# A change to a kernel

A Trainium2 kernel in raw Bass. Each change is traced through the code before it is run; then its result is given, and at the end why.

## The inputs

From the reference program:

~~~python
kernel_name = 'mk_metaformer_d2_conv_nchw128_r2_aad092'
~~~

The reference program's inputs, by name, type and shape:

~~~text
x: float32 [8, 64, 64, 64]
L0_conv_kernel_base: complex64 [513, 64, 64]
L0_ffn_router_w: float32 [64, 8]
L0_ffn_router_b: float32 [8]
L0_ffn_expert_w: float32 [8, 64, 64]
L0_ffn_expert_b: float32 [8, 64]
L1_conv_kernels: float32 [64, 1, 29, 29]
L1_ffn_router_w: float32 [64, 8]
L1_ffn_router_b: float32 [8]
L1_ffn_expert_w: float32 [8, 64, 64]
L1_ffn_expert_b: float32 [8, 64]
~~~

## The kernel

This version passes the check below. Parts that the changes do not touch are left out, as marked.

~~~python
# ... lines 1 to 4 stand in the diff
F32 = mybir.dt.float32
F16 = mybir.dt.float16
I32 = mybir.dt.int32
ALU = mybir.AluOpType
ACT = mybir.ActivationFunctionType
AX = mybir.AxisListType
B, C, H, W = 8, 64, 64, 64
P = 128
MODES = 32
NF = MODES // 2 + 1
NJ = 2 * NF
HI, WI = 8, 16
HB, WB = H // HI, W // WI
NT = HB * WB * B
BO, BP, B2 = 2, 2, 2
BH, BQ = 2, 4
KS = 29
NE = 8
# ... lines 23 to 27 left out
WINDOW = 1834
CENTRE = 31 * PITCH + 23
TAP_SCALE = 256.0
def spectral_constants():
    f = np.arange(NF)
    n = np.arange(64)
    ang = 2 * np.pi * np.outer(n, f) / 64
    basis = np.stack([np.cos(ang), np.sin(ang)], -1)
    basis[:, 0, 1] = 0.0
    basis[np.abs(basis) < 1e-12] = 0.0
    gain = np.where((f >= 1) & (f < NF - 1), 2.0, 1.0)
# ... lines 39 to 49 stand in the diff
    def halves(m):
        m = m.reshape(P, -1)
        high = m.astype(np.float16)
        return np.concatenate([high, (m - high).astype(np.float16)], 1)
    two = two.reshape(P, 2 * NJ)
    return two.astype(np.float32), halves(two), halves(inv_h), halves(inv_c)
def metaformer(nc, x_chan, x_rows, x_tok, spec_pairs, spec_last, dft, dft16, inv_h, inv_c, ident, ident16,
               experts0, experts1, rank, taps, out):
    ctx = ExitStack()
    with ctx:
        def sb(name, cols, dt=F32):
            return ctx.enter_context(nc.sbuf_tensor(name, [P, cols], dt))
        def sem(name):
            return ctx.enter_context(nc.semaphore(name))
        pair = [ctx.enter_context(nc.psum_tensor(f"pair{i}", [P, 1024], F32)) for i in range(4)]
        bank = [pair[i // 2][:, 512 * (i % 2):512 * (i % 2) + 512] for i in range(8)]
        R1 = sb("R1", NT * C)
        X = sb("X", NT * C)
        R3 = sb("R3", 2 * 64 * P + 8 * P)
        XV = X[:, :].rearrange("p (t c) -> p t c", c=C)
        def f16(region, a, n):
# ... lines 71 to 77 stand in the diff
        o = N1 + N2 + NF * 2 * B
# ... lines 79 to 89 stand in the diff
        k_raw = [R1[:, 8832 + 1088 * i:8832 + 1088 * (i + 1)].rearrange("p (b o) -> p b o", b=17) for i in range(3)]
# ... lines 91 to 97 stand in the diff
        work = sb("work", 1480)
        stat = work[:, 0:384].rearrange("p (g k) -> p g k", k=6)
# ... lines 100 to 102 left out
        wa = work[:, 960:1220].bitcast(F16)
        wb = work[:, 1220:1480].bitcast(F16)
        u = [R3[:, 2048 * i:2048 * (i + 1)].bitcast(F16) for i in range(2)]
        vh = [R3[:, 4096 + 2048 * i:4096 + 2048 * (i + 1)].bitcast(F16) for i in range(2)]
# ... lines 107 to 122 left out
        taps_16 = R1[:, 7680:7680 + TAPS // 2].bitcast(F16)
        taps_dram = nc.dram_tensor("taps_halves", [2, C, P, WINDOW], F16, kind="Internal")
        bands = [R3[:, WINDOW * i:WINDOW * (i + 1)].bitcast(F16).rearrange("p (s n) -> p s n", s=2)
                 for i in range(4)]
        o = 4 * WINDOW
        blocks = [R3[:, o + NBLOCK * P * i:o + NBLOCK * P * (i + 1)].bitcast(F16).rearrange(
            "p (s y x m) -> p s y x m", s=2, y=BY, x=BX) for i in (1, 0)]
        o += 2 * NBLOCK * P
        plane = [R3[:, o + 1024 * i:o + 1024 * (i + 1)] for i in range(2)]
# ... lines 132 to 138 stand in the diff
        dft_in = sem("dft_in")
        rank_in = sem("rank_in")
# ... lines 141 to 151 left out
        h_dft = sem("h_dft")
# ... lines 153 to 155 left out
        room_clear = sem("room_clear")
# ... lines 157 to 164 left out
        last_low = sem("last_low")
        mixed = sem("mixed")
# ... lines 167 to 172 stand in the diff
        inv1_high = sem("inv1_high")
        inv1_low = sem("inv1_low")
# ... lines 175 to 194 left out
        y_used = sem("y_used")
# ... lines 196 to 200 left out
        taps_out = sem("taps_out")
# ... lines 202 to 211 left out
        plane_normed = sem("plane_normed")
        plane_high = sem("plane_high")
        plane_low = sem("plane_low")
# ... lines 215 to 220 left out
        CT = 32
        NCHUNK = NT // CT
        NPAIR = CT // 2
        EC = NE * C
        SCALE = 64.0
        WEIGHT_STEPS = 7
        EW = (NE - 1) * C
# ... lines 228 to 234 left out
        GATE_STEPS = 15
# ... lines 236 to 248 stand in the diff
        PARTS_AT = (0, 1, 1, 3, 3, 4, 5, 7)
        SQUARE_AT, EXP_AT, ROOT_AT = 11, 12, 14
# ... lines 251 to 255 left out
        PW = W // 2
# ... lines 257 to 261 left out
        FIRST_H = 27
# ... lines 263 to 268 stand in the diff
        LAST_AFTER, EDGE_AFTER = 3, 4
        MIX_ORDER = (0, 1, "last", 2, "edge", 3, 4, 5, 6, 7)
        NMIX = len(MIX_ORDER)
# ... lines 272 to 280 left out
        def c_dft_bank(n):
            return bank[n % 8 if n < 24 else n % 4]
        def mixed_count(item):
# ... lines 284 to 294 stand in the diff
            by_vector = sum(low_by_vector(n) for n in range(count))
# ... lines 296 to 310 left out
        def _(sp):
# ... lines 312 to 334 left out
            sp.dma_start(dft16_sb[:, :], dft16).then_inc(const_in, 16)
# ... lines 336 to 341 left out
            sp.dma_start(inv_h_sb[:, :], inv_h).then_inc(const_in, 16)
            sp.dma_start(inv_c_sb[:, :], inv_c).then_inc(const_in, 16)
            sp.dma_start(ident_sb[:, :], ident).then_inc(const_in, 16)
            sp.dma_start(ident16_sb[:, :], ident16).then_inc(const_in, 16)
            for t in range(NSTEP):
# ... lines 347 to 353 left out
                if t == 2:
                    sp.wait_ge(piece_measured, len(UNITS))
                    for i in range(4):
                        n = NT * C // 4
# ... lines 358 to 361 left out
            for r in BLOCKS:
                sp.dma_start(taps_f32[r], taps).then_inc(taps_in, 16)
# ... lines 364 to 370 stand in the diff
            def load_bands(c, i):
                src = bass.AP(taps_dram[:, :, :, :].tensor, c * P * WINDOW,
                              [[WINDOW, P], [C * P * WINDOW, 2], [1, WINDOW]])
                sp.dma_start(bands[i], src).then_inc(bands_in[i], 16)
# ... lines 375 to 395 left out
            store(NT - 8, 4)
            sp.wait_ge(sum_copied, 2 * NOCT * NCHUNK)
            store(NT - 4, 4)
            sp.wait_ge(stored, (2 * NCHUNK + 2) * 16)
        def group_added(eng, g):
            if g in POOLED:
                eng.wait_ge(inv2_read_p, POOLED.index(g) + 1)
            else:
# ... lines 404 to 410 stand in the diff
                pool.tensor_tensor(out_, src, high_, ALU.subtract).then_inc(c_dft_low, 1)
            def unit_root(i, part):
                base = i * PIECE_STEPS
                piece, g0, g1 = UNITS[i]
                at = slice(g0, g1)
# ... lines 416 to 429 left out
                elif part == 2:
                    step(5)
                    pool.tensor_tensor(total, total, minus_half_c.to_broadcast([P, g1 - g0]), ALU.mult)
                    pool.tensor_tensor(t, seed, seed, ALU.mult).then_inc(piece_step, 1)
                    step(6)
                    pool.tensor_tensor(t, t, gap, ALU.mult).then_inc(piece_step, 1)
                elif part == 3:
                    step(7)
                    pool.tensor_tensor(t, t, three_halves.to_broadcast([P, g1 - g0]), ALU.add).then_inc(piece_step, 1)
# ... lines 439 to 441 left out
                    pool.tensor_tensor(root, seed, t, ALU.mult).then_inc(piece_step, 1)
                    step(9)
                    pool.tensor_tensor(shift, total, root, ALU.mult).then_inc(piece_step, 1)
# ... lines 445 to 454 left out
            for n in range(32):
# ... lines 456 to 458 left out
                for part in range(3):
                    if n - part in ROOT_FROM:
                        unit_root(ROOT_FROM[n - part], part)
                if n == 18:
                    pool.wait_ge(c_dft, 16)
                    pool.memset(R1[:, 2304:6656], 0.0).then_inc(zeros_ready, 1)
                if n == 24:
                    pool.wait_ge(c_dft, 20)
# ... lines 467 to 474 stand in the diff
                both = stat[:, 32 * q:32 * q + CT, :]
                total, half_gap, spread = tok_tmp[0], tok_tmp[1], tok_tmp[2]
                pool.wait_ge(stats_ready, n + 1)
                if not (layer == 0 and isinstance(k, int) and k == 0):
# ... lines 479 to 486 left out
            def token_newton(layer, k, q):
# ... lines 488 to 492 left out
                pool.tensor_tensor(t, seed, seed, ALU.mult).then_inc(tok_step, 1)
                pool.wait_ge(tok_step, base + 6)
                pool.tensor_tensor(t, t, minus_half_var, ALU.mult).then_inc(tok_step, 1)
                pool.wait_ge(tok_step, base + 7)
                pool.tensor_tensor(t, t, three_halves.to_broadcast([P, CT]), ALU.add).then_inc(tok_step, 1)
                pool.wait_ge(tok_step, base + 8)
                pool.tensor_tensor(root, seed, t, ALU.mult).then_inc(tok_step, 1)
                pool.wait_ge(tok_step, base + 9)
                pool.tensor_tensor(shift, half_mean, root, ALU.mult).then_inc(tok_step, 1)
            for n, g in enumerate(POOLED):
                pool.wait_ge(inv2_read_s, n + 1)
                xt = X[:, g * B * C:(g + 1) * B * C].rearrange("p (h q c) -> p h q c", h=BH, q=BQ)
                src = staged[n % 2].rearrange("p (q h c) -> p h q c", q=BQ, h=BH)
                pool.tensor_tensor(xt, xt, src, ALU.add).then_inc(inv2_read_p, 1)
# ... lines 507 to 511 left out
            def add_quad(layer, k, g):
                n = (layer * NCHUNK + k) * NQUAD + g
                pr = prods[g % 4]
                pool.wait_ge(y_used, 2 * n + 2)
                pool.tensor_tensor(pr[:, :, 192:384], pr[:, :, 0:192], pr[:, :, 192:384], ALU.add).then_inc(half_ready, 1)
            def add_again(layer, k, g):
# ... lines 518 to 520 left out
                if not (isinstance(k, int) and k == 0 and layer == 0):
# ... lines 522 to 524 left out
            def early_root(part):
                at = slice(0, EARLY)
                stats = stat_all[:, at, :]
                shift, root = plane_shift[:, at], plane_root[:, at]
# ... lines 529 to 535 stand in the diff
                elif part == 1:
                    pool.wait_ge(early_step, 2)
                    pool.tensor_tensor(spread, gap, spread, ALU.add).then_inc(early_step, 1)
                elif part == 2:
                    pool.wait_ge(early_step, 5)
                    pool.tensor_tensor(shift, total, minus_half.to_broadcast([P, EARLY]), ALU.mult)
                    pool.tensor_tensor(t, seed, seed, ALU.mult).then_inc(early_step, 1)
                elif part == 3:
                    pool.wait_ge(early_step, 6)
                    pool.tensor_tensor(t, t, gap, ALU.mult).then_inc(early_step, 1)
                elif part == 4:
                    pool.wait_ge(early_step, 7)
                    pool.tensor_tensor(t, t, three_halves.to_broadcast([P, EARLY]), ALU.add).then_inc(early_step, 1)
                elif part == 5:
                    pool.wait_ge(early_step, 8)
                    pool.tensor_tensor(root, seed, t, ALU.mult).then_inc(early_step, 1)
# ... lines 552 to 565 left out
            def normalise_plane(g, q):
                if not isinstance(g, int) or g >= 2:
                    pool.wait_ge(plane_low, g - 1)
                src = XV[:, :, bass.ds(4 * g, 4)].rearrange("p t c -> p c t")
                dst = plane[q].rearrange("p (c t) -> p c t", c=4)
# ... lines 571 to 578 stand in the diff
                    pool.wait_ge(blocks_ready, C)
                    pool.wait_ge(low_blocks_ready, C)
# ... lines 581 to 599 left out
                    expert_chunk(layer, 2 * m + 2, 0, True)
                for k in range(5, NCHUNK):
# ... lines 602 to 607 stand in the diff
                        normalise_plane(2 * m + 1, 1)
        @block.vector
        def _(dve):
# ... lines 611 to 659 left out
            def stats_part(layer, k, q, i):
                n = layer * NCHUNK + k
                if i == 0 and not (layer == 0 and isinstance(k, int) and k < 2):
                    dve.wait_ge(tok_step, (n - 2) * TOK_STEPS + 1)
                for t in range(4 * i, 4 * i + 4):
                    last = dve.bn_stats(stat[:, 32 * q + t, :], X[:, bass.ds(k * CT * C + t * C, C)])
                if i == 7:
                    last.then_inc(stats_ready, 1)
# ... lines 668 to 706 left out
            def row_low(t, parts=(0, 1)):
                raw, row = k_raw[t % 3], k_row[t % 3]
                for i in parts:
                    r = BLOCKS[i]
                    dve.wait_ge(k_high, 2 * t + i + 1)
                    dve.scalar_tensor_tensor(out=row[r, 1, :, r], in0=raw[r], scalar=SCALE, in1=row[r, 0, :, r],
                                             op0=ALU.mult, op1=ALU.subtract).then_inc(k_low, 1)
# ... lines 714 to 734 left out
            for n in range(4, 16):
                h_dft_low_part(n)
                if n in (8, 11):
# ... lines 738 to 749 stand in the diff
                for i in finished_banks(t):
                    mixed_low_part(i)
                if t + 3 < NSTEP:
                    row_low(t + 3)
                if t == LAST_AFTER:
                    mixed_low_part("last")
                if t == EDGE_AFTER:
                    mixed_low_part("edge")
# ... lines 758 to 765 stand in the diff
                    src = bank[g % 4][:, 256 * w:256 * (w + 1)].rearrange("p (k i) -> p k i", i=HI)
                    last = dve.scalar_tensor_tensor(out=v_columns(g, 1)[:, :, w, :], in0=src, scalar=DOWN2,
                                                    in1=v_columns(g, 0)[:, :, w, :], op0=ALU.mult, op1=ALU.subtract)
                last.then_inc(inv1_low, 1)
                if g % 4 == 3 and g // 4 < WEIGHT_STEPS:
                    weights_part(0, g // 4)
            def low_parts(layer, k, j):
# ... lines 773 to 775 left out
                src = xn[j] if layer and k == 0 else xn_psum
# ... lines 777 to 821 left out
            def weigh_pair(layer, k, q, p):
# ... lines 823 to 825 left out
                if p % 2 == 0 and not (isinstance(k, int) and k == 0 and layer == 0 and p < 8):
                    dve.wait_ge(quarter_ready, (layer * NCHUNK + k) * NQUAD + p // 2 - 3)
                g = gate[q][:, 14 * p:14 * p + 14].rearrange("p (t e) -> p t e", t=2)
                dve.tensor_tensor(pr.rearrange("p t (e c) -> p t e c", c=C),
                                  pair[p % 2][:, :].rearrange("p (t e c) -> p t e c", t=2, c=C)[:, :, 0:NE - 1, :],
                                  g.unsqueeze(3).to_broadcast([P, 2, NE - 1, C]), ALU.mult).then_inc(y_used, 1)
            def expert_chunk(layer, k, q, following, normed, ahead):
                dve.wait_ge(gate_step, (layer * NCHUNK + k + 1) * GATE_STEPS)
# ... lines 834 to 848 stand in the diff
                        continue
                    if following and p in LOW_AT[LOW_AHEAD:]:
                        low_parts(layer, k + 1, LOW_AT.index(p))
                    for i in range(8):
                        if ahead and p == PARTS_AT[i]:
                            stats_part(layer, k + 3, 1 - q, i)
# ... lines 855 to 865 left out
            def taps_low():
                dve.wait_ge(taps_step, 1)
                r = BLOCKS[1]
                dve.scalar_tensor_tensor(out=taps_16[r], in0=taps_f32[r], scalar=TAP_SCALE, in1=taps_16[r],
                                         op0=ALU.mult, op1=ALU.subtract).then_inc(taps_step, 1)
            def plane_stats(lo, hi):
# ... lines 872 to 875 left out
                for t in range(lo, hi):
                    last = dve.bn_stats(stat_all[:, t, :], XV[:, t, :])
# ... lines 878 to 881 left out
            def first_plane(i, lo, hi):
                src = XV[:, :, lo:hi].rearrange("p t c -> p c t")
                dst = plane[0].rearrange("p (c t) -> p c t", c=4)[:, lo:hi, :]
                m = plane_root if i else plane_shift
                m = m.unsqueeze(1).to_broadcast([P, hi - lo, NT])
                if i:
                    dve.wait_ge(first_step, 1 if lo == 0 else 3)
                    last = dve.tensor_tensor(dst, dst, m, ALU.mult)
                else:
                    last = dve.tensor_tensor(dst, src, m, ALU.add)
# ... lines 892 to 954 left out
            def normalise_first(j, i):
                at = slice(8 * j, 8 * j + 8)
                dst = xn[j].rearrange("p (t c) -> p t c", c=C)
                if i == 0:
                    if j == 0:
                        dve.wait_ge(tok_step, (NCHUNK + 1) * TOK_STEPS)
                    last = dve.tensor_tensor(dst, XV[:, at, :], small[1][:, at].unsqueeze(2).to_broadcast([P, 8, C]),
                                             ALU.mult)
                else:
                    dve.wait_ge(tok_normed_v, 2 * j + 1)
                    last = dve.tensor_tensor(dst, dst, small[0][:, at].unsqueeze(2).to_broadcast([P, 8, C]), ALU.add)
                last.then_inc(tok_normed_v, 1)
            dve.wait_ge(x_in, 64)
            for g in range(32):
                if g not in POOLED:
                    dve.wait_ge(inv2, g + 1)
                    xt = X[:, g * B * C:(g + 1) * B * C].rearrange("p (h q c) -> p h q c", h=BH, q=BQ)
                    src = bank[g % 4][:, :].rearrange("p (q h c) -> p h q c", q=BQ, h=BH)
                    dve.tensor_tensor(xt, xt, src, ALU.add).then_inc(inv2_read_v, 1)
# ... lines 974 to 992 left out
            for layer in range(2):
                if layer:
                    for k in range(2):
                        for i in range(8):
                            stats_part(1, k, k, i)
                    for j in range(4):
                        normalise_first(j, 0)
                        normalise_first(j, 1)
# ... lines 1001 to 1007 stand in the diff
                dve.wait_ge(weights_step, (layer + 1) * WEIGHT_STEPS)
# ... lines 1009 to 1022 left out
        def _(act):
# ... lines 1024 to 1028 left out
            def h_dft_high_part(n):
                a0, na = A_GROUPS[n % 4]
                b = n // 4 % 2 * 4 + n // 8 * 2
                act.wait_ge(h_dft, n + 1)
# ... lines 1033 to 1055 left out
            def row_high(t, parts=(0, 1)):
# ... lines 1057 to 1061 left out
                for i in parts:
                    r = BLOCKS[i]
                    act.mul(k_row[t % 3][r, 0, :, r], k_raw[t % 3][r], SCALE).then_inc(k_high, 1)
# ... lines 1065 to 1086 left out
            lo, hi = BLOCKS
            for part, a0, a1, sign in ((lo, 0, 17, 1.0), (hi, 0, 16, -1.0), (hi, 16, 17, 1.0)):
                act.mul(xswap[part, :, a0:a1, 0, :], xf2[part, :, a0:a1, :, NJ - 1], -sign)
# ... lines 1090 to 1098 stand in the diff
                if t + 3 < NSTEP:
                    row_high(t + 3)
                if t == LAST_AFTER:
# ... lines 1102 to 1111 stand in the diff
                act.mul(v_columns(g, 0), bank[g % 4][:, :].rearrange("p (w k i) -> p k w i", w=2, i=HI), DOWN2
                        ).then_inc(inv1_high, 1)
            act.mul(ident_scaled, ident_sb[:, :], SCALE).then_inc(ident_ready, 1)
            def square_gap(layer, k):
                base = (layer * NCHUNK + k) * TOK_STEPS
                act.wait_ge(tok_step, base + 1)
                act.activation(tok_tmp[3], tok_tmp[1], ACT.Square, scale=4.0).then_inc(tok_step, 1)
            def root_seed(layer, k):
                base = (layer * NCHUNK + k) * TOK_STEPS
                act.wait_ge(tok_step, base + 3)
                act.activation(tok_tmp[4], tok_tmp[3], ACT.Identity, bias=minus_half_eps, scale=-0.5 / C)
                act.activation(tok_tmp[5], tok_tmp[3], ACT.Ln, bias=eps, scale=1.0 / C).then_inc(tok_step, 1)
                act.wait_ge(tok_step, base + 4)
                act.activation(tok_tmp[6], tok_tmp[5], ACT.Exp, scale=-0.5).then_inc(tok_step, 1)
            def normalise(layer, k, q, j, tiles=range(8)):
# ... lines 1127 to 1132 left out
                for t in tiles:
                    at = 8 * j + t
                    last = act.activation(xn_psum[:, t * C:(t + 1) * C], X[:, bass.ds(k * CT * C + at * C, C)],
# ... lines 1136 to 1139 left out
                last.then_inc(tok_normed, 1)
# ... lines 1141 to 1151 left out
            def copy_parts(layer, k, q, j):
# ... lines 1153 to 1156 left out
                src = bank[4 + j % 2] if layer and k == 0 else bank[4]
# ... lines 1158 to 1169 left out
            def copy_last(layer, i):
                at = (NT - 8 + 4 * i) * C
                if i == 0:
                    act.wait_ge(last_summed, layer + 1)
                    act.mul(X[:, at:at + 256], bank[7][:, 0:256], 1.0 / SCALE).then_inc(last_copied, 1)
                else:
                    act.wait_ge(summed, (layer + 1) * NCHUNK * NOCT)
                    act.mul(X[:, at:at + 256], bank[5][:, 0:256], 1.0 / SCALE).then_inc(sum_copied, 1)
# ... lines 1178 to 1188 left out
            def taps_high():
                act.wait_ge(taps_in, 32)
                act.mul(taps_16, taps_f32, TAP_SCALE).then_inc(taps_step, 1)
            def start_chunk(layer):
                for p in range(NPAIR):
# ... lines 1194 to 1199 left out
                        k, j = START_NORMS[p - 1]
                        normalise(layer, k, k % 2, j, range(4, 8))
# ... lines 1202 to 1216 stand in the diff
            def expert_chunk(layer, k, q, following, normed, ahead):
                for p in range(NPAIR):
# ... lines 1219 to 1238 left out
            def unpack_low(c, i, j):
                act.wait_ge(bands_in[i], 16 * ((c - i) // 4 + 1) if isinstance(c, int) else 16 * c[1] + 16)
# ... lines 1241 to 1243 left out
                act.copy(block_words(j, 1), band_words(i, 1)).then_inc(low_blocks_ready, 1)
# ... lines 1245 to 1255 left out
            for g in range(32):
                if g in POOLED:
# ... lines 1258 to 1261 left out
                    act.copy(staged[n % 2], bank[g % 4][:, :]).then_inc(inv2_read_s, 1)
# ... lines 1263 to 1275 left out
            for layer in range(2):
                if layer:
# ... lines 1278 to 1285 left out
                    square_gap(1, 1)
                    high_first(3)
                    copy_parts(1, 0, 0, 2)
                    root_seed(1, 1)
# ... lines 1290 to 1296 stand in the diff
                    expert_chunk(layer, 2 * m + 1, 1, True, True, True)
# ... lines 1298 to 1321 left out
        def _(pe):
            def dft_over_c(n):
# ... lines 1324 to 1327 left out
                for j in range(4):
                    mm = pe.matmul(c_dft_bank(n)[:, j * 68:(j + 1) * 68], xb[:, (4 * n + j) * P:(4 * n + j + 1) * P],
                                   dft_sb[:, :], start=True, stop=True)
                mm.then_inc(c_dft, 1)
            def dft_over_h(n):
# ... lines 1333 to 1340 left out
                for j in range(na):
                    k = b2 * NJ + 2 * (a0 + j)
                    for s, t in HALF_PAIRS:
                        mm = pe.matmul(bank[4 + n % 4][:, j * 68:(j + 1) * 68],
# ... lines 1345 to 1347 left out
                mm.then_inc(h_dft, 1)
            pe.wait_ge(dft_in, 16)
            for n in range(32):
                dft_over_c(n)
                if n == FIRST_H:
                    pe.wait_ge(const_in, 5 * 16)
# ... lines 1354 to 1358 left out
            def mix(dst, matrix, x_, first=True, last=True):
                for s, t in HALF_PAIRS:
# ... lines 1361 to 1387 stand in the diff
            for t in range(NSTEP):
                pe.wait_ge(k_low, 2 * t + 2)
                row = k_row[t % 3]
                for i, (a, b) in enumerate(matrices(t)):
                    if a != b:
                        mix(mixed_at(b, a), lambda s: row[:, s, i, :], freq(b, a))
                    mm = mix(mixed_at(a, b), lambda s: row[:, s, i, :], freq(a, b))
                    if b == 15 and a % 2 == 1:
                        mm.then_inc(mixed, 1)
                if t < NSTEP - 1:
                    mm.then_inc(stepped, 1)
                if t == LAST_AFTER:
                    mix_last()
# ... lines 1401 to 1407 stand in the diff
                        pe.wait_ge(turned_read_s, a // 2 - 1)
                    else:
# ... lines 1410 to 1432 stand in the diff
                n = (layer * NCHUNK + k) * 4 + j
# ... lines 1434 to 1437 left out
                out_ = bank[4 + j % 2 if start else 4].bitcast(F16)
                for t in range(8):
                    mm = pe.transpose(out_[:, t * P:(t + 1) * P], parts[j][:, t * P:(t + 1) * P], ident16_sb[:, :])
                mm.then_inc(across, 1)
            def route(layer, k, q, j):
# ... lines 1443 to 1446 left out
                for t in range(8 * j, 8 * j + 8):
                    dst = bank[6][:, t * NE:(t + 1) * NE]
                    pe.matmul(dst, u[q][:, t * P:(t + 1) * P], wa[:, EC:EC + NE], start=True, stop=False)
                    mm = pe.matmul(dst, vh[q][:, t * P:(t + 1) * P], wb[:, EC:EC + NE], start=False, stop=True)
                if j == 3:
                    mm.then_inc(logits_ready, 1)
            def expert_pair(layer, k, q, p):
                n = (layer * NCHUNK + k) * NPAIR + p
                if not (isinstance(k, int) and k == 0 and layer == 0 and p < 2):
                    pe.wait_ge(y_used, n - 1)
                for i in range(2):
                    t = 2 * p + i
                    dst = pair[p % 2][:, i * EC:i * EC + EW]
                    pe.matmul(dst, u[q][:, t * P:(t + 1) * P], wa[:, 0:EW], start=True, stop=False)
                    mm = pe.matmul(dst, vh[q][:, t * P:(t + 1) * P], wb[:, 0:EW], start=False, stop=True)
                mm.then_inc(y_ready, 1)
            def sum_octet(layer, k, q, o):
# ... lines 1464 to 1467 left out
                for i in range(2):
# ... lines 1469 to 1474 left out
                    for t in range(8 * o + 4 * i, 8 * o + 4 * i + 4):
                        dst = bank[7][:, C * (t - 8 * o):C * (t - 8 * o + 1)]
# ... lines 1477 to 1597 left out
    last = kb[f ** 2 + (NF - 1) ** 2].transpose(2, 3, 0, 1)
    dft, dft16, inv_h, inv_c = spectral_constants()
# ... lines 1600 to 1623 left out
~~~

## The check

Each version is built for the chip and then run in the instruction-level simulator with its race detector on. The run must end, and the outputs must be finite and agree with the reference within bounds. A version can fail by a data race, a semaphore race, a deadlock, NaN or inf, wrong values, a read of memory that it has not written, or a refusal by the build. The simulator fills memory that was never written with NaN and refuses most reads of bytes that still belong to an earlier tile.

## Change 1, to the kernel above

~~~diff
--- before.py
+++ after.py
@@ -1,4 +1,5 @@
 from contextlib import ExitStack
+from itertools import product
 import numpy as np
 import concourse.bass as bass
 from concourse import mybir
@@ -39,11 +40,11 @@
     two = np.zeros((2, 64, 2, NJ))
     for i in range(2):
         two[i, :, i, :] = basis.reshape(64, NJ)
-    inv_h = np.zeros((P, 2, BQ, 64))
+    inv_h = np.zeros((2, BQ, NF - 1, BQ, 64))
     inv_c = np.zeros((NF, BH, 2, BH, 64))
     for q in range(BQ):
         for cs in range(2):
-            inv_h[q * NF:(q + 1) * NF, cs, q, :] = (basis[:, :, cs] * gain).T
+            inv_h[cs, q, :, q, :] = (basis[:, :-1, cs] * gain[:-1]).T
     for h in range(BH):
         inv_c[:, h, :, h, :] = (basis * gain[:, None]).transpose(1, 2, 0)
     inv_c = np.concatenate([inv_c.reshape(2 * NJ, -1), np.zeros((P - 2 * NJ, 2 * 64))])
@@ -71,7 +72,7 @@
             return region[:, a:a + n].bitcast(F16)
         xb = R1[:, :]
         xr = X[:, :].rearrange("p (g c) -> p g c", c=C)
-        N1, N2, ND = BO * 2 * NJ * W, NF * NJ * B, 2 * W * 2 * NJ
+        N1, N2, ND, NE4 = BO * 2 * NJ * W, NF * NJ * B, W * 2 * NJ, 2 * W * 2 * BQ
         xf1 = f16(R3, 0, N1).rearrange("p (s o k w) -> p s o k w", s=2, o=BO, w=W)
         xf2 = f16(R3, N1, N2).rearrange("p (s a b k) -> p s a b k", s=2, a=NF, b=B)
         xswap = f16(R3, N1 + N2, NF * 2 * B).rearrange("p (s a i b) -> p s a i b", s=2, a=NF, b=B)
@@ -79,11 +80,15 @@
         last_raw = R3[:, o:o + 18 * P].rearrange("p (b o) -> p b o", b=18)
         o += 18 * P + 32
         scaled = [R3[:, o + 272 * i:o + 272 * (i + 1)] for i in range(4)]
-        z_flat = f16(R3, 0, N2 + 32)
-        z = f16(R3, 0, N2).rearrange("p (s a g f) -> p s a g f", s=2, a=NF, f=NF)
+        NZ = NF * 16 * 16
+        z = f16(R3, 0, NZ).rearrange("p (s a g f) -> p s a g f", s=2, a=NF, f=16)
+        z_edge = f16(R3, NZ, N2 - NZ).rearrange("p (s q i a b) -> p s q i a b", s=2, q=BQ, i=2, a=NF)
         D0 = 7200
         d_flat = f16(R3, D0, ND + 32)
-        d = f16(R3, D0, ND).rearrange("p (s w k) -> p s w k", s=4, w=W)
+        d = f16(R3, D0, ND).rearrange("p (s w k) -> p s w k", s=2, w=W)
+        edges_flat = R3[:, D0 + ND + 32:D0 + ND + 32 + NE4]
+        edges = edges_flat.bitcast(F16).rearrange("p (s w q i) -> p s w q i", s=2, w=W, q=BQ)
+        edge_order = f16(R3, D0 + ND + 32 + NE4, P // 2)
         v = R1[:, :].bitcast(F16).rearrange("p (s q y x j i) -> p s q y x j i", s=2, q=BQ, y=HB, x=WB, i=HI)
         k_last = f16(R1, 0, 18 * P).rearrange("p (s b o) -> p s b o", s=2, b=18)
         k_row = [f16(R1, 2304 + 2176 * i, 2176).rearrange("p (s b o) -> p s b o", s=2, b=17) for i in range(3)]
@@ -91,7 +96,7 @@
         staged = [R3[:, 12288 + 512 * i:12288 + 512 * (i + 1)] for i in range(2)]
         dft_sb = sb("dft_sb", 2 * NJ)
         dft16_sb = sb("dft16_sb", 2 * 2 * NJ, F16)
-        inv_h_sb = sb("inv_h_sb", 2 * 2 * BQ * 64, F16)
+        inv_h_sb = sb("inv_h_sb", 2 * BQ * 64, F16)
         inv_c_sb = sb("inv_c_sb", 2 * BH * 64, F16)
         ident_sb = sb("ident_sb", P)
         ident16_sb = sb("ident16_sb", P, F16)
@@ -132,7 +137,7 @@
         o += 2048
         stat_all = R1[:, 14336:14336 + NT * 6].rearrange("p (t k) -> p t k", k=6)
         plane_shift, plane_root = work[:, 0:NT], work[:, NT:2 * NT]
-        plane_tmp = [R1[:, 5120 + NT * i:5120 + NT * (i + 1)] for i in range(5)]
+        plane_tmp = [R1[:, 8960 + NT * i:8960 + NT * (i + 1)] for i in range(5)]
         high = R1[:, 0:NT * C // 2].bitcast(F16).rearrange("p (c t) -> p c t", c=C)
         low = R1[:, NT * C // 2:NT * C].bitcast(F16).rearrange("p (c t) -> p c t", c=C)
         const_in = sem("const_in")
@@ -167,6 +172,10 @@
         mixed_high = sem("mixed_high")
         mixed_low = sem("mixed_low")
         turned = sem("turned")
+        edges_turned = sem("edges_turned")
+        edges_copied = sem("edges_copied")
+        edges_negated = sem("edges_negated")
+        order_ready = sem("order_ready")
         turned_read_s = sem("turned_read_s")
         turned_read_v = sem("turned_read_v")
         inv1 = sem("inv1")
@@ -236,13 +245,11 @@
         NQUAD = NPAIR // 2
         NOCT = NPAIR // 4
         NORM_AT, LOW_AT, TURN_AT, ROUTE_AT = (4, 8, 12, 0), (6, 10, 14, 2), (9, 13, 1, 5), (0, 1, 3, 7)
-        FIRST_ROUTE = (2, 5, 7, 9)
+        FIRST_ROUTE = (2, 4, 6, 8)
         START_NORMS = {1: (1, 2), 3: (1, 3), 5: (2, 0), 8: (2, 1), 12: (2, 2)}
         START_LOWS = {1: (1, 1), 3: (1, 2), 5: (1, 3), 7: (2, 0), 10: (2, 1), 14: (2, 2)}
         START_TURNS = {0: (1, 0), 3: (1, 1), 5: (1, 2), 7: (1, 3), 9: (2, 0), 13: (2, 1)}
-        START_GATES = {9: (0, 1), 10: (2, 3), 11: (4, 5), 12: (6, 7), 13: (8, 9), 14: (10, 11), 15: (12, 13, 14)}
         START_PARTS = (2, 3, 4, 4, 5, 6, 7, 8)
-        START_EXP = 13
         NORM_AHEAD, LOW_AHEAD, TURN_AHEAD = 3, 3, 2
         SUM_AT, COPY_AT, SUM_LAG = 0, 1, 2
         GATES_AT = {8: (0, 1), 9: (2, 3), 10: (4, 5), 11: (6, 7), 12: (8, 9), 13: (10, 11), 14: (12, 13, 14)}
@@ -263,6 +270,7 @@
         HALF_PAIRS = ((0, 0), (0, 1), (1, 0))
         ONES = float(np.array([1.0, 1.0], np.float16).view(np.float32)[0])
         BLOCKS = (slice(0, 64), slice(64, 128))
+        EDGE_ROWS = (slice(0, 2 * NF), slice(64, 64 + 2 * NF))
         DOWN1, DOWN2 = 1.0 / 64, 1.0 / 64
         SYMMETRIC = [(a, b) for a in range(16) for b in range(a, 16)]
         NSTEP, PER_STEP = 8, 17
@@ -284,11 +292,14 @@
             return MIX_ORDER.index(item) + 1
         def mixed_views(item, s):
             if item == "edge":
-                return bank[1][:, 0:256].rearrange("p (a g) -> p a g", a=16), z[:, s, 0:16, :, 16]
+                return [(bank[1][:, 0:256].rearrange("p (k n) -> p k n", k=8),
+                         z_edge[:, s, :, :, 0:16, :].rearrange("p q i a b -> p (q i) (a b)"))]
             if item == "last":
-                return bank[0][:, 0:NF * 16].rearrange("p (f g) -> p g f", f=NF), z[:, s, 16, :, :]
-            return (bank[item].rearrange("p (a f g) -> p a g f", a=2, f=16),
-                    z[:, s, 2 * item:2 * item + 2, :, 0:16])
+                return [(bank[0][:, 0:256].rearrange("p (f g) -> p g f", f=16), z[:, s, 16, :, :]),
+                        (bank[0][:, 256:272].rearrange("p (k b) -> p k b", b=2),
+                         z_edge[:, s, :, :, 16, :].rearrange("p q i b -> p (q i) b"))]
+            src = bank[item].rearrange("p (a f g) -> p a g f", a=2, f=16)
+            return [(src[:, r], z[:, s, 2 * item + r, :, :]) for r in range(2)]
         def low_by_vector(n):
             return n >= 16 and n % 2 == 1
         def wait_c_dft_low(eng, count):
@@ -364,7 +375,7 @@
             sp.wait_ge(taps_step, TAPS_STEPS)
             for p in range(P):
                 at = (WI - 1 - p // HI) * PITCH + HI - 1 - p % HI
-                sp.wait_ge(y_used, 12 + 2 * p // 3)
+                sp.wait_ge(y_used, 12 + 17 * p // 20)
                 sp.dma_start(taps_dram[:, :, p, :].rearrange("s c n -> (s c) n"),
                              taps_16[:, at:at + WINDOW]).then_inc(taps_out, 16)
             sp.wait_ge(taps_out, P * 16)
@@ -404,7 +415,6 @@
                 eng.wait_ge(inv2_read_v, g + 1 - sum(o < g for o in POOLED))
         @block.gpsimd
         def _(pool):
-            pool.memset(R3[:, D0 + ND:D0 + ND + 32], 0.0).then_inc(room_clear, 1)
             def c_dft_low_part(n):
                 pool.wait_ge(c_dft_high, n + 1)
                 out_, src, high_ = low_columns(n)
@@ -467,8 +477,13 @@
                     pool.memset(R1[:, 6656:8832], 0.0).then_inc(zeros_ready, 1)
                 if n and not low_by_vector(n - 1):
                     c_dft_low_part(n - 1)
-            pool.wait_ge(h_dft, 16)
-            pool.memset(R3[:, N2:N2 + 32], 0.0).then_inc(room_clear, 1)
+            pool.wait_ge(mixed, NMIX)
+            pool.memset(R3[:, D0 + ND:D0 + ND + 32 + NE4], 0.0).then_inc(room_clear, 1)
+            pool.wait_ge(const_in, 5 * 16)
+            pool.memset(edge_order[:, 4 * NF:P], 0.0)
+            for i, r in enumerate(BLOCKS):
+                pool.tensor_copy(edge_order[:, 0:4 * NF].rearrange("p (k i) -> p k i", i=2)[:, :, i],
+                                 ident16_sb[:, 64 * i:64 * i + 2 * NF]).then_inc(order_ready, 1)
             pool.wait_ge(x_in, 64)
             def centre_tokens(layer, k, q):
                 n = layer * NCHUNK + k
@@ -529,7 +544,6 @@
                 total, gap, spread, t, seed = (m[:, at] for m in plane_tmp)
                 if part == 0:
                     pool.wait_ge(early_measured, 1)
-                    pool.wait_ge(taps_out, P * 16)
                     pool.tensor_tensor(total, stats[:, :, 1], stats[:, :, 4], ALU.add)
                     pool.tensor_tensor(gap, stats[:, :, 1], stats[:, :, 4], ALU.subtract)
                     pool.tensor_tensor(spread, stats[:, :, 2], stats[:, :, 5], ALU.add).then_inc(early_step, 1)
@@ -571,8 +585,6 @@
                 shift, root = (m.unsqueeze(1).to_broadcast([P, 4, NT]) for m in (plane_shift, plane_root))
                 pool.tensor_tensor(dst, src, shift, ALU.add).then_inc(plane_centred, 1)
                 pool.wait_ge(plane_centred, g)
-                if isinstance(g, int):
-                    pool.wait_ge(plane_normed, 1)
                 pool.tensor_tensor(dst, dst, root, ALU.mult).then_inc(plane_normed, 1)
             for layer in range(2):
                 if layer:
@@ -602,6 +614,7 @@
                     expert_chunk(layer, k, k % 2, False)
                 if layer == 0:
                     pool.wait_ge(plane_step, PLANE_STEPS)
+                    pool.wait_ge(plane_low, 1)
                     normalise_plane(1, 1)
                     with pool.Fori(1, GROUPS // 2) as m:
                         normalise_plane(2 * m, 0)
@@ -738,12 +751,9 @@
                     row_low(1, (n // 11,))
             row_low(2)
             def mixed_low_part(item):
-                src, low_ = mixed_views(item, 1)
-                _, high_ = mixed_views(item, 0)
                 dve.wait_ge(mixed_high, mixed_count(item))
-                for r in (slice(None),) if len(src.shape) == 3 else (0, 1):
-                    at = (slice(None), r)
-                    last = dve.scalar_tensor_tensor(out=low_[at], in0=src[at], scalar=DOWN1, in1=high_[at],
+                for (src, low_), (_, high_) in zip(mixed_views(item, 1), mixed_views(item, 0)):
+                    last = dve.scalar_tensor_tensor(out=low_, in0=src, scalar=DOWN1, in1=high_,
                                                     op0=ALU.mult, op1=ALU.subtract)
                 last.then_inc(mixed_low, 1)
             for t in range(NSTEP):
@@ -758,8 +768,14 @@
             for a in range(1, NF, 2):
                 dve.wait_ge(turned, a + 1)
                 dve.tensor_copy(d[:, :, :, 4 * a:4 * a + 4],
-                                bank[4 + a % 4].bitcast(F16).rearrange("p (s j w) -> p s w j", s=4, w=W)
+                                bank[4 + a % 4].bitcast(F16)[:, 0:512].rearrange("p (s j w) -> p s w j", s=2, w=W)
                                 ).then_inc(turned_read_v, 1)
+                if a == 3:
+                    dve.wait_ge(edges_copied, 4)
+                    for r in EDGE_ROWS:
+                        dve.tensor_scalar(edges[r, :, :, :, 2:4].rearrange("p s w q i -> p (s w q) i"),
+                                          edges[r, :, :, :, 0:2].rearrange("p s w q i -> p (s w q) i"),
+                                          -1.0, None, ALU.mult).then_inc(edges_negated, 1)
             for g in range(32):
                 dve.wait_ge(inv1_high, g + 1)
                 for w in range(2):
@@ -834,15 +850,12 @@
                 for p in range(NPAIR):
                     weigh_pair(layer, k, q, p)
                     if k == 0:
-                        if layer and p < 2:
-                            for i in range(4 + 2 * p, 6 + 2 * p):
-                                stats_part(layer, 2, 0, i)
                         if p in START_LOWS:
                             low_parts(layer, *START_LOWS[p])
                         for i in range(8):
                             if p == START_PARTS[i]:
                                 stats_part(layer, 3, 1, i)
-                        for i in START_GATES.get(p, ()):
+                        for i in GATES_AT.get(p, ()):
                             gate_part(layer, 1, 1, i)
                         if not layer and p == 13:
                             taps_low()
@@ -1001,7 +1014,7 @@
                         if j:
                             low_parts(1, 0, j - 1)
                     low_parts(1, 0, 3)
-                    for i in range(4):
+                    for i in range(8):
                         stats_part(1, 2, 0, i)
                 group_added(dve, 31)
                 group_added(dve, POOLED[-1])
@@ -1090,9 +1103,14 @@
                 last = act.mul(xswap[part, :, a0:a1, 1, :], xf2[part, :, a0:a1, :, NJ - 2], sign)
             last.then_inc(swapped, 1)
             def mixed_high_part(item):
-                src, high_ = mixed_views(item, 0)
                 act.wait_ge(mixed, mixed_count(item))
-                act.mul(high_, src, DOWN1).then_inc(mixed_high, 1)
+                if item in ("edge", "last"):
+                    views = mixed_views(item, 0)
+                else:
+                    views = [(bank[item].rearrange("p (a f g) -> p a g f", a=2, f=16), z[:, 0, 2 * item:2 * item + 2, :, :])]
+                for src, high_ in views:
+                    last = act.mul(high_, src, DOWN1)
+                last.then_inc(mixed_high, 1)
             for t in range(NSTEP):
                 for i in finished_banks(t):
                     mixed_high_part(i)
@@ -1102,10 +1120,17 @@
                     mixed_high_part("last")
                 if t == EDGE_AFTER:
                     mixed_high_part("edge")
+            act.wait_ge(edges_turned, 1)
+            act.wait_ge(room_clear, 1)
+            for r in EDGE_ROWS:
+                for s in range(2):
+                    act.copy(edges[r, s, :, :, 0:2],
+                             bank[0].bitcast(F16)[r, 512 * s:512 * (s + 1)].rearrange("p (q i w) -> p w q i", q=BQ, i=2)
+                             ).then_inc(edges_copied, 1)
             for a in range(0, NF, 2):
                 act.wait_ge(turned, a + 1)
                 act.copy(d[:, :, :, 4 * a:4 * a + 4],
-                         bank[4 + a % 4].bitcast(F16).rearrange("p (s j w) -> p s w j", s=4, w=W)
+                         bank[4 + a % 4].bitcast(F16)[:, 0:512].rearrange("p (s j w) -> p s w j", s=2, w=W)
                          ).then_inc(turned_read_s, 1)
             for g in range(32):
                 act.wait_ge(inv1, g + 1)
@@ -1202,15 +1227,11 @@
                     if p in START_TURNS:
                         k, j = START_TURNS[p]
                         copy_parts(layer, k, k % 2, j)
-                    if p == 1:
-                        square_gap(layer, 2)
-                    if p == 2:
-                        root_seed(layer, 2)
                     if not layer and p == 10:
                         taps_high()
                     if p == SQUARE_AT:
                         square_gap(layer, 3)
-                    if p == START_EXP:
+                    if p == EXP_AT:
                         exp_second(layer, 1)
                     if p == ROOT_AT:
                         root_seed(layer, 3)
@@ -1290,7 +1311,9 @@
                     copy_parts(1, 0, 0, 3)
                     act.wait_ge(parts_copied, NCHUNK * 4 + 4)
                     normalise(1, 1, 1, 0)
+                square_gap(layer, 2)
                 exp_second(layer, 0)
+                root_seed(layer, 2)
                 normalise(layer, 1, 1, 1)
                 start_chunk(layer)
                 for m in range(2):
@@ -1361,27 +1384,30 @@
                     mm = pe.matmul(dst, matrix(s), x_(t), start=(first and s == 0 and t == 0),
                                    stop=(last and s == 1))
                 return mm
-            def freq(a, b, part=slice(0, P)):
-                return lambda t: xf2[part, t, a, :, 2 * b:2 * b + 2].rearrange("p b s -> p s b")
-            def swap(a, part=slice(0, P)):
-                return lambda t: xswap[part, t, a, :, :].rearrange("p s b -> p (s b)")
+            def freq(a, b):
+                return lambda t: xf2[:, t, a, :, 2 * b:2 * b + 2].rearrange("p b s -> p s b")
+            def edge_freq(a, part=slice(0, P)):
+                return lambda t: xf2[part, t, a, :, 32:34].rearrange("p (b q) s -> p s b q", q=BQ)
+            def edge_swap(a, part=slice(0, P)):
+                return lambda t: xswap[part, t, a, :, :].rearrange("p s (b q) -> p s b q", q=BQ)
             def mix_last():
                 pe.wait_ge(last_low, 1)
                 pe.wait_ge(swapped, 1)
                 pe.wait_ge(mixed_low, mixed_count(0))
-                for b in range(NF):
-                    dst = bank[0][:, b * 16:(b + 1) * 16]
-                    mm = mix(dst, lambda s: k_last[:, s, b, :], freq(16, b), last=(b < 16))
-                mm = mix(dst, lambda s: k_last[:, s, 17, :], swap(16), first=False)
+                for b in range(16):
+                    mix(bank[0][:, b * 16:(b + 1) * 16], lambda s: k_last[:, s, b, :], freq(16, b))
+                dst = bank[0][:, 256:272].rearrange("p (q i b) -> p i b q", q=BQ, i=2)
+                mix(dst, lambda s: k_last[:, s, 16, :], edge_freq(16), last=False)
+                mm = mix(dst, lambda s: k_last[:, s, 17, :], edge_swap(16), first=False)
                 mm.then_inc(mixed, 1)
             def mix_edge():
                 lo, hi = BLOCKS
                 pe.wait_ge(mixed_low, mixed_count(1))
                 for b in range(16):
                     for part, real, imag in ((lo, lo, hi), (hi, hi, lo)):
-                        dst = bank[1][part, b * 16:(b + 1) * 16]
-                        mix(dst, lambda s: k_last[part, s, b, real], freq(b, 16, part), last=False)
-                        mm = mix(dst, lambda s: k_last[part, s, b, imag], swap(b, part), first=False)
+                        dst = bank[1][part, 0:256].rearrange("p (q i a b) -> p a i b q", q=BQ, i=2, a=16)[:, b]
+                        mix(dst, lambda s: k_last[part, s, b, real], edge_freq(b, part), last=False)
+                        mm = mix(dst, lambda s: k_last[part, s, b, imag], edge_swap(b, part), first=False)
                 mm.then_inc(mixed, 1)
             def mixed_at(a, f):
                 return bank[a // 2][:, 256 * (a % 2) + 16 * f:256 * (a % 2) + 16 * f + 16]
@@ -1401,7 +1427,15 @@
                 if t == EDGE_AFTER:
                     mix_edge()
             pe.wait_ge(mixed_low, NMIX)
-            pe.wait_ge(room_clear, 2)
+            for c, r in enumerate(EDGE_ROWS):
+                for s in range(2):
+                    for q in range(BQ):
+                        for i in range(2):
+                            at = ((s * BQ + q) * 2 + i) * W
+                            mm = pe.transpose(bank[0].bitcast(F16)[r, at:at + W],
+                                              z_edge[BLOCKS[c], s, q, i, :, :].rearrange("p a b -> p (a b)"),
+                                              ident16_sb[BLOCKS[c], BLOCKS[c]])
+            mm.then_inc(edges_turned, 1)
             for a in range(NF):
                 if a >= 4:
                     if a % 2 == 0:
@@ -1410,23 +1444,30 @@
                         pe.wait_ge(turned_read_v, a // 2 - 1)
                 out_ = bank[4 + a % 4].bitcast(F16)
                 for s in range(2):
-                    for j in range(4):
-                        at = ((s * NF + a) * 4 + j) * 4 * NF
-                        mm = pe.transpose(out_[:, (4 * s + j) * P:(4 * s + j + 1) * P], z_flat[:, at:at + P],
-                                          ident16_sb[:, :])
+                    for i, j, c in product(range(2), repeat=3):
+                        at = (4 * s + 2 * j + c) * W
+                        mm = pe.transpose(out_[BLOCKS[i], at:at + W],
+                                          z[BLOCKS[c], s, a, 8 * i + 4 * j:8 * i + 4 * j + 4, :].rearrange("p g f -> p (g f)"),
+                                          ident16_sb[BLOCKS[c], BLOCKS[c]])
                 mm.then_inc(turned, 1)
             pe.wait_ge(turned_read_s, 9)
             pe.wait_ge(turned_read_v, 8)
+            pe.wait_ge(edges_negated, 2)
+            pe.wait_ge(room_clear, 1)
+            pe.wait_ge(order_ready, 2)
             for g in range(32):
                 if g >= 4:
                     pe.wait_ge(inv1_low, g - 3)
                 for j in range(2):
-                    for cs in range(2):
-                        for s, t in HALF_PAIRS:
-                            at = ((s * 2 + cs) * W + 2 * g + j) * 4 * NF
-                            mm = pe.matmul(bank[g % 4][:, j * 256:(j + 1) * 256], d_flat[:, at:at + P],
-                                           inv_h_sb[:, (2 * t + cs) * 256:(2 * t + cs + 1) * 256],
-                                           start=(cs == 0 and s == 0 and t == 0), stop=(cs == 1 and s == 1))
+                    dst = bank[g % 4][:, j * 256:(j + 1) * 256]
+                    for s, t in HALF_PAIRS:
+                        at = (s * W + 2 * g + j) * 4 * NF
+                        pe.matmul(dst, d_flat[:, at:at + P], inv_h_sb[:, t * 256:(t + 1) * 256],
+                                  start=(s == 0 and t == 0), stop=False)
+                    for s in range(2):
+                        mm = pe.matmul(dst.rearrange("p (q y i) -> p q y i", q=BQ, i=4), edge_order[0:W + 2 * NF, :],
+                                       edges[0:W + 2 * NF, s, 2 * g + j, :, :].unsqueeze(2).to_broadcast([W + 2 * NF, BQ, 16, 4]),
+                                       start=False, stop=(s == 1))
                 mm.then_inc(inv1, 1)
             pe.wait_ge(inv1_low, 32)
             def turn_tokens(layer, k, q, j):
~~~

### Trace

1. Hunks in order.
- `product` imported. `inv_h` rebuilt as (cs, q, 16 f, q, 64), row f=16 dropped.
- `ND` halves to 64*68=4352; `NE4`=1024. `z` loses f=16; `z_edge`, `edges`, `edge_order` are new views of R3. `inv_h_sb` has 512 f16 columns.
- `plane_tmp` moves from R1 5120 to 8960.
- Four semaphores added. `FIRST_ROUTE` changes; `START_GATES` and `START_EXP` give way to `GATES_AT` and `EXP_AT`.
- `EDGE_ROWS` (0:34, 64:98); `mixed_views` returns lists. Tap stores wait on `12 + 17 * p // 20`.
- Pool: `room_clear` becomes one memset after `mixed` 10; `edge_order` is built; the `taps_out` wait leaves `early_root`; the `plane_normed` wait is replaced by `plane_low` 1.
- DVE: `mixed_low_part` views, 512-wide turned copies, negation of edges, layer 1 stats for chunk 2 all ahead of the chunk.
- ACT: `mixed_high_part`, edge copies, `square_gap`/`root_seed` of chunk 2 hoisted.
- PE: edge mixes, edge transposes into bank 0, 64x64 turns into banks 4 to 7, new first inverse.

2. Do the sizes and the R3 map fit? NZ=17*256=4352 columns, 8704 f16 = 2*17*16*16. N2=17*34*8=4624, so `z_edge` has 272 columns, 544 f16 = 2*4*2*17*2. `d` is 7200..11552, pad to 11584, `edges` to 12608 (2048 f16 = 2*64*4*4), `edge_order` to 12672. `xf2` is 8704..13328, so pad, edges and order all lie on it. Its last reader is PE in step 7 of the mix; `pool.wait_ge(mixed, NMIX)` needs 10 increments, and item 7's comes on a=b=15, the final matmul. Matmuls complete in program order, so the memset is ordered. `staged` at 12288 overlaps `edges`, but ACT writes it after `inv2`, which PE issues after every inverse-1 matmul.

3. Do the mix views agree? `edge_freq(16)` gives [P, s2, b2, q4] with batch = 4b+q. The destination `"p (q i b) -> p i b q"` of bank 0 columns 256:272 is 2,2,4. `"(k b)"` with k=8 then matches `z_edge[..., 16, :]`, as q has stride 68 and i stride 34, which merge into 8 steps. The item "edge" uses 256 columns as (q,i,a,b), and the target (q i)(a b) is 8 by 32. Each accumulation group finishes before another `start` clears bits. Columns 0:256 of bank 0 plus 16 are all written. These close.

4. Edge transposes. PE first does `pe.wait_ge(mixed_low, NMIX)`, so bank 0's readers are finished. at runs 0, 64, ... 960; 960+64=1024 f16 is exactly 2 KiB. Input [64,34] with a 64x64 identity gives 34 partitions at 0 or 64, and c chooses both row and column tile, so the two tiles use different quadrants. ACT waits `edges_turned` and `room_clear` 1, then copies four times: (q i w) to [w,q,i], three free dimensions.

5. Edge negation. DVE at a=3 waits `edges_copied` 4. ACT issues those copies before its a=0 turn copy and needs only PE's edge transposes and Pool's memset, so no ring forms. Input slots 0:2 and output slots 2:4 are disjoint. PE waits `edges_negated` 2 before overwriting bank 0, which orders ACT's reads of it.

6. Turns. For a=0, i=0, j=0, c=0: output partitions 0:64, columns 0:64; the last, i=j=c=1, s=1, ends at 512. Output partition is 64*cs+16*q+f, the row order of `inv_h`. `d` column 4a+2j+c holds the result, all 512 f16 columns on 128 partitions written. But c=0 and c=1 come from different row tiles and go to the same bank and quadrants. The Trainium skill (PSUM, PE tiling) says such writes from different row tiles can run together and collide on silicon. Pairs (c=0, c=1) are adjacent in issue order with no wait between. Whether the simulator models concurrency inside the PE queue is not shown; it is one engine in program order, with disjoint bytes. This remains a possible conflict.

7. First inverse. at for s=1, g=31, j=1 is 127*68=8636; +128=8764, inside 8704+64, whose tail is zeroed. Columns 68..127 of the stationary operand are finite leftovers as the window reads the next w. Frequency 16 has cos 1,0,-1,0 and sin 0,1,0,-1 with gain 1; `edges` slots i=0..3 hold re, im, -re, -im, repeated 16 times over y: n=4y+i. Correct.

8. Does `edge_order` route rows correctly? Edge row is 64c+2a+b. Order column 2k+c with k=2a+b gives 4a+2b+c, the column of `d`. Rows 34:64 of `edges` are zero by the memset, so K=98 reads no NaN. `const_in` 80 covers `ident16`, and `order_ready` 2 is waited. The memset of columns 68:128 precedes both copies; each Q7 core handles its own partitions in sequence, so the later count covers it.

9. Pool now blocks until `mixed` 10. Its c-DFT work is finished before that, and mixing needs DVE, ACT, PE and SP only. No cycle.

10. `plane_tmp` at 8960..10240: lines giving TAPS and other R1 views are left out, so freedom of that range during layer 0 cannot be confirmed. It overlaps `low` for c=6..15, but Pool writes plane 1 only after `plane_step` reaches PLANE_STEPS, so the temporaries are finished. Without the `taps_out` wait, safety rests on the unseen end of `taps_16`.

11. Plane ordering: `plane_low` 1 comes from plane 0 being split, so `plane_normed` is already 1 before Pool's increment for plane 1. The later `plane_low` g-1 waits are retained. This closes on the printed `pool.wait_ge(plane_low, 1)`.

12. Tap stores: p=127 waits 12+107=119, and layer 0 gives 128 counts. Reachable.

13. Hoisted ACT work: `square_gap(layer, 2)` waits for Pool's centring of chunk 2 before `exp_second(layer, 0)`. For layer 1, DVE now gives all eight stats parts ahead of its gate wait, matching the hoist; the `layer and p < 2` parts are gone, and layer 0's are ahead too. Pool's position of centring (588 to 599) is left out; if it followed an `add_quad` of chunk 0 there would be a deadlock. The DVE shift suggests it does not.

14. Start schedule: route j=3 at p=8 follows the turn at p=7, whose low part is at DVE p=5. DVE's stats for chunk 3 end at p=8 before the gate parts there. Gate parts 8..14 with exp at 12 match the steady chunk's `GATES_AT` and `EXP_AT`.

15. Weighing: the algebra, layouts and waits of the new transform close. Left open are the hidden Pool order (D), the R1 range (B) and the row-tile writes (B). The riskiest new access is the memset and copies over `xf2`, closed by `pool.wait_ge(mixed, NMIX)`. The forecast is a pass.

Verdict before the run: it passes the check (chance of passing: 76 in 100).

### Result

The version failed with a data race.

~~~text
PsumBankConflict: PSUM bank conflict (core 0): PE WRITE(pair2) and the earlier PE WRITE(pair2) both use PSUM bank 4, partitions 0-31, and nothing orders them: the earlier instruction is PE instruction #1379 and engine PE is only synchronized with PE instructions through #1346. PSUM collision: two Tensor Engine matmuls from different row tiles (stationary operands at SBUF partitions 0 and 64, tiling mode 64x64) write the same PSUM bank quadrant (partitions 0-63 and 0-63) without ordering. The PE array runs different row tiles of one tiling mode concurrently; on trn2 this is NRT error 1004 (PSUM_COLLISION) at 4 or more fp32 columns per matmul and silently wrong sums at 1-2 columns.
Prior Instruction I-7981 :  PE Matmult out=[dt.float16@pair2_set:[[2048, 64], [1, 64]]] in=[dt.float16@ident16_sb_set:[[128, 64], [1, 64]], dt.float16@R3_set:[[34816, 64], [1, 64]]] start_tensor_calc=True stop_tensor_calc=True is_transpose=True tile_size=(64, 64) tile_position=(0, 0) 
Current Instruction I-7982 :  PE Matmult out=[dt.float16@pair2_set+64:[[2048, 64], [1, 64]]] in=[dt.float16@ident16_sb_set+8256:[[128, 64], [1, 64]], dt.float16@R3_set+2228224:[[34816, 64], [1, 64]]] start_tensor_calc=True stop_tensor_calc=True is_transpose=True tile_size=(64, 64) tile_position=(64, 0) 
~~~

## Trying a fix

Step 6 found it: I-7981 (c=0, SBUF partition 0) and I-7982 (c=1, partition 64) share `pair2`, bank 4, `BLOCKS[0]`. A repair must put both channel halves on one row tile; a 128-row transpose fills the same two adjacent 64-column blocks.

~~~diff
--- before.py
+++ after.py
@@ -1445,9 +1445,9 @@
                 out_ = bank[4 + a % 4].bitcast(F16)
                 for s in range(2):
-                    for i, j, c in product(range(2), repeat=3):
-                        at = (4 * s + 2 * j + c) * W
-                        mm = pe.transpose(out_[BLOCKS[i], at:at + W],
-                                          z[BLOCKS[c], s, a, 8 * i + 4 * j:8 * i + 4 * j + 4, :].rearrange("p g f -> p (g f)"),
-                                          ident16_sb[BLOCKS[c], BLOCKS[c]])
+                    for i, j in product(range(2), repeat=2):
+                        at = (4 * s + 2 * j) * W
+                        mm = pe.transpose(out_[BLOCKS[i], at:at + P],
+                                          z[:, s, a, 8 * i + 4 * j:8 * i + 4 * j + 4, :].rearrange("p g f -> p (g f)"),
+                                          ident16_sb[:, :])
                 mm.then_inc(turned, 1)
             pe.wait_ge(turned_read_s, 9)
~~~

Each transpose now takes 128 rows by 64 columns, so only the column tile varies, and `i` separates the output quadrants. Column 64*c+w of each output matches the old placement, leaving `d` unchanged; eight transposes still fill 512 columns. The edge transposes already use different quadrants for their two row tiles. What remains is a fault hidden behind this one, in the unseen Pool order or the R1 range of `plane_tmp`. A pass is likelier. Chance of passing: 77 in 100.

The patched version passed the check.

The run confirms that the turns, with one stationary row tile of 128 rows, raise no bank conflict, and that the hidden Pool order and the R1 range of `plane_tmp` pass this check; the patched version was not run on a chip. The patch cures the fault and adds no wait. Putting both channel halves on one row tile was one choice, not a must: separate banks, or a wait between the two row tiles, would also remove the conflict. It gives up the 64-row input tiles of the turns. The edge transposes need no mending: `EDGE_ROWS` keeps their row tiles in different quadrants.

## Why change 1 failed

The deciding rule is in the message and in the Trainium skill's PSUM page: different row tiles of one tiling mode may not write one bank and quadrant at the same time, and software must order them. Before the change, full 128-partition transposes used a single row tile, so queue order was enough. A chip would likely be harmed: each 64-column f16 transpose fills 32 words per partition, well above the smallest width that raised the error.

The trace in hindsight. Step 6 found the exact pair and the rule, saying such writes "can run together and collide on silicon". It then weakened this with "it is one engine in program order, with disjoint bytes". Neither ground answers the hazard: the collision goes by bank and quadrant, not by address, and queue order is not enough across row tiles of one tiling mode. The check counts a PSUM bank conflict as a failure, so step 15 should have ranked this first, instead of saying that the waits of the new transform close, calling the accesses over `xf2` the riskiest and forecasting a pass.

The open points in steps 10 and 13 were not faults under this check: the patched version passed with those lines unchanged.

To carry over. When a full-array transpose or matmul is split into row tiles, list for each pair of PE writes that no wait orders, adjacent or not, the stationary start partitions, PSUM banks and output quadrants. Different row tiles of one tiling mode on one bank and quadrant need separate banks or quadrants, a real wait or an explicit drain, or a merge into one row tile, even with disjoint columns.
